# A change to a kernel

A Trainium2 kernel in raw Bass. Each change is traced through the code before it is run; then its result is given, and at the end why.

## The inputs

From the reference program:

~~~python
kernel_name = 'mk_decoder_preln_d1_seqx_r8_a9c4f9'
~~~

The reference program's inputs, by name, type and shape:

~~~text
x: float32 [32, 100, 256]
ctx_512: float32 [32, 1444, 64]
L0_attn_Wq: float32 [256, 256]
L0_attn_bq: float32 [256]
L0_attn_Wk: float32 [256, 256]
L0_attn_bk: float32 [256]
L0_attn_Wv: float32 [256, 256]
L0_attn_bv: float32 [256]
L0_attn_Wg: float32 [256, 256]
L0_attn_bg: float32 [256]
L0_attn_Wo: float32 [256, 256]
L0_attn_bo: float32 [256]
L0_attn_gn_w: float32 [256]
L0_attn_gn_b: float32 [256]
L0_attn_decay: float32 [16]
L0_xattn_Wq: float32 [2048, 256]
L0_xattn_w_kc_q: float32 [16, 128, 192]
L0_xattn_w_kc_kv: float32 [16, 128, 64]
L0_xattn_W_qr: float32 [16, 192, 64]
L0_xattn_W_kr: float32 [16, 64, 64]
L0_xattn_Wo: float32 [256, 2048]
L0_ffn_w1: float32 [704, 256]
L0_ffn_w2: float32 [704, 256]
L0_ffn_w3: float32 [256, 704]
~~~

## The kernel

This version passes the check below. Parts that the changes do not touch are left out, as marked.

~~~python
from contextlib import ExitStack
import numpy as np
import concourse.bass as bass
from concourse import mybir
F32 = mybir.dt.float32
F32R = mybir.dt.float32r
ALU = mybir.AluOpType
ACT = mybir.ActivationFunctionType
AX = mybir.AxisListType
B, S, E = 32, 100, 256
H, HD = 16, 16
L, DC = 1444, 64
# ... lines 13 to 16 left out
GB = 4
NG = B // GB
GT = GB * S
EPS = 1e-5
class Signal:
    def __init__(self, ctx, nc, name, each, credit=0):
        self.sem = ctx.enter_context(nc.semaphore(name))
        self.each, self.credit = each, credit
    def at(self, k, count):
        return k * self.each + (count + self.credit)
# ... lines 27 to 32 left out
def wait(eng, sem, value):
    if not (isinstance(value, int) and value <= 0):
        eng.wait_ge(sem, value)
class Ahead:
# ... lines 37 to 39 left out
    def tensor(self, name, shape, src):
        t = self.ctx.enter_context(self.nc.sbuf_tensor(f"{self.name}_{name}", shape, F32, side="right"))
        self.loads.append((t, src))
# ... lines 43 to 46 left out
    def wait(self, eng):
        eng.wait_ge(self.loaded, 16 * len(self.loads))
# ... lines 49 to 51 left out
        for parity in (1, 0):
            slot(i * 2 + (2 - parity), parity, True)
    slot(NG - 1, 1, False)
def is_first(k):
    return isinstance(k, int) and k == 0
# ... lines 57 to 61 left out
        for parity in (1, 0):
# ... lines 63 to 66 left out
def phase_retention(nc, d, ahead):
    with ExitStack() as ctx:
# ... lines 69 to 72 left out
        def sig(name, each, credit=0):
            return Signal(ctx, nc, "a_" + name, each, credit)
# ... lines 75 to 101 left out
        kT = sb("kT", [P, EC, GT])
# ... lines 103 to 109 left out
        den = sb("den", [S, GB, H])
# ... lines 111 to 195 left out
        def _(sp):
# ... lines 197 to 204 left out
            def slot(k, parity, more):
                if more:
                    load(k + 2, parity)
                if not is_first(k):
# ... lines 209 to 224 left out
        def _(pool):
# ... lines 226 to 235 left out
            pool.tensor_scalar(gnw[:], gnw[:], 0.5, 1.0, ALU.mult, ALU.mult).then_inc(gn_halved.sem, 1)
            pool.tensor_scalar(gnb[:], gnb[:], 0.5, 1.0, ALU.mult, ALU.mult).then_inc(gn_halved.sem, 1)
# ... lines 238 to 241 left out
            def weigh_gate(k):
                pool.wait_ge(y_ready.sem, y_ready.at(k, 0))
                pool.wait_ge(gate_ready.sem, gate_ready.at(k, 1))
                for out, t in ((gatew, gnw), (gateb, gnb)):
                    pool.tensor_tensor(out[:], gate[:], t[:].unsqueeze(1).broadcast_to([S, GB, E]),
                                       ALU.mult).then_inc(gate_weighed.sem, 1)
            def slot(k, parity, more):
                if more:
                    rows_rstd(k + 1)
                if not is_first(k):
# ... lines 252 to 255 left out
                pool.tensor_tensor(x1[:, parity], x[:, parity], bo[:].unsqueeze(1).broadcast_to([S, GB, E]),
                                   ALU.add).then_inc(res_biased.sem, 1)
# ... lines 258 to 261 left out
        def _(act):
# ... lines 263 to 272 left out
            def copy_qk(k, w):
                if w == 0:
                    wait(act, q_spread1.sem, q_spread1.at(k - 1, 1))
                else:
                    act.wait_ge(sc_filled.sem, sc_filled.at(k - 1, 16))
                for c, (dst, u) in enumerate(((qT, 2), (qT, 3)) if w == 0 else ((kT, 4), (kT, 5))):
# ... lines 279 to 295 left out
            def slot(k, parity, more):
# ... lines 297 to 309 left out
                if not is_first(k):
# ... lines 311 to 323 left out
        def _(dve):
# ... lines 325 to 330 left out
            def row_variances(k):
# ... lines 332 to 336 left out
                dve.tensor_scalar(veps[:], mv[:, :, 1], EPS, None, ALU.add).then_inc(row_veps.sem, 1)
            def normalise(k, parity, half):
                dve.wait_ge(row_rstd.sem, row_rstd.at(k, 1))
                dve.wait_ge(unit.sem, unit.at(k - 1, 2))
                for b in half:
                    dve.tensor_scalar(xn[:, b], x[:, parity, b], mv[:, b, 0:1], rstd[:, b:b + 1],
                                      ALU.subtract, ALU.mult).then_inc(xn_ready.sem, 1)
# ... lines 344 to 353 left out
            def read_vg(k, parity, b):
                u = 6 + b
                dve.wait_ge(unit.sem, unit.at(k, u + 1))
                dve.tensor_tensor(vaug[:, parity, b, :, 0:HD],
                                  ring[0:S, u % 2, 0:E].rearrange("p (h e) -> p h e", h=H),
                                  bvg[:, 0:E].rearrange("p (h e) -> p h e", h=H),
                                  ALU.add).then_inc(dve_read.sem, 1)
                dve.tensor_tensor(z[:, parity, b], ring[0:S, u % 2, E:2 * E], bvg[:, E:2 * E],
                                  ALU.add).then_inc(dve_read.sem, 1)
            def mask_scores(k, b, between={}):
                dve.wait_ge(av_filled.sem, av_filled.at(k, b - 1))
                for j in range(4):
                    dve.wait_ge(sc_filled.sem, sc_filled.at(k, 4 * b + j + 1))
                    dve.tensor_tensor(ret[:, b % 2, 4 * j:4 * j + 4],
                                      sc[0:S, j % 2, 0:GT].rearrange("p (h s) -> p h s", h=4),
                                      dmask[:, 4 * j:4 * j + 4], ALU.mult).then_inc(sc_masked.sem, 1)
# ... lines 370 to 372 left out
            def scale_attn(k, b):
                dve.wait_ge(av_turned.sem, av_turned.at(k, b + 1))
                dve.tensor_scalar(neg[:, b], turned[:, :, HD], -1.0, 1.0, ALU.mult,
                                  ALU.max).then_inc(sums_negated.sem, 1)
                dve.wait_ge(sums_negated.sem, sums_negated.at(k, b + 1))
                dve.scalar_tensor_tensor(den[:, b], turned[:, :, HD], 1.0, neg[:, b], ALU.max,
                                         ALU.max).then_inc(sums_clipped.sem, 1)
                dve.wait_ge(sums_clipped.sem, sums_clipped.at(k, b + 1))
                dve.reciprocal(rec[:, b], den[:, b]).then_inc(sums_inverted.sem, 1)
                dve.wait_ge(sums_inverted.sem, sums_inverted.at(k, b + 1))
                dve.tensor_tensor(att[:, b * H:(b + 1) * H], turned[:, :, 0:HD],
                                  rec[:, b].unsqueeze(2).broadcast_to([S, H, HD]),
                                  ALU.mult).then_inc(att_scaled.sem, 1)
            def wide(t):
                return t[:].unsqueeze(2).broadcast_to([S, GB * H, HD])
            def spread_upper(k):
                dve.wait_ge(act_read.sem, act_read.at(k, 4))
                dve.wait_ge(sc_filled.sem, sc_filled.at(k - 1, 16))
                for h in range(8):
                    cp = dve.tensor_scalar(qm[:, 1, h], qT[:, 1], headmask[:, h:h + 1], None, ALU.mult)
                cp.then_inc(q_spread1.sem, 1)
            def sum_heads(k):
                dve.wait_ge(att_scaled.sem, att_scaled.at(k, GB))
                dve.tensor_reduce(s1[:], att[:], AX.X, ALU.add).then_inc(gn_sum.sem, 1)
            def centre(k):
                dve.wait_ge(gn_sum.sem, gn_sum.at(k, 1))
                dve.tensor_scalar(mean[:], s1[:], 1.0 / HD, None, ALU.mult).then_inc(gn_mean.sem, 1)
                dve.wait_ge(gn_mean.sem, gn_mean.at(k, 1))
                dve.tensor_tensor(cent[:], att[:], wide(mean), ALU.subtract).then_inc(gn_centred.sem, 1)
            def variance(k):
                dve.wait_ge(gn_squared.sem, gn_squared.at(k, 1))
                dve.tensor_reduce(s2[:], gn[:].rearrange("p b (h e) -> p (b h) e", h=H), AX.X,
                                  ALU.add).then_inc(gn_sqsum.sem, 1)
                dve.wait_ge(gn_sqsum.sem, gn_sqsum.at(k, 1))
                dve.tensor_scalar(gveps[:], s2[:], 1.0 / HD, EPS, ALU.mult, ALU.add).then_inc(gn_veps.sem, 1)
            def scale_norm(k):
                dve.wait_ge(gn_rstd.sem, gn_rstd.at(k, 1))
                dve.tensor_tensor(gn[:].rearrange("p b (h e) -> p (b h) e", h=H), cent[:], wide(grstd),
                                  ALU.mult).then_inc(gn_scaled.sem, 1)
            def apply_gate(k):
                dve.wait_ge(gate_weighed.sem, gate_weighed.at(k, 2))
                dve.wait_ge(gn_scaled.sem, gn_scaled.at(k, 1))
                dve.tensor_tensor(gn[:], gn[:], gatew[:], ALU.mult).then_inc(gn_weighted.sem, 1)
                dve.wait_ge(gn_weighted.sem, gn_weighted.at(k, 1))
                dve.wait_ge(y_turned.sem, y_turned.at(k, 0))
                dve.tensor_tensor(y[:], gn[:], gateb[:], ALU.add).then_inc(y_ready.sem, 1)
            def make_gate(k, parity):
                dve.wait_ge(gate_tanh.sem, gate_tanh.at(k, 1))
                dve.wait_ge(gate_weighed.sem, gate_weighed.at(k, 0))
                dve.scalar_tensor_tensor(gate[:], gate[:], 1.0, z[:, parity], ALU.add,
                                         ALU.mult).then_inc(gate_ready.sem, 1)
            def add_output(k, parity, b):
# ... lines 425 to 427 left out
                dve.tensor_tensor(x1[:, parity, b], po[0:S, b % 2, 0:E], x1[:, parity, b],
                                  ALU.add).then_inc(x1_ready.sem, 1)
            def slot(k, parity, more):
                before = not is_first(k)
# ... lines 432 to 435 left out
                mask_scores(k, 2, {0: lambda: normalise(k + 1, 1 - parity, (0, 1)),
                                   1: lambda: normalise(k + 1, 1 - parity, (2, 3)),
# ... lines 438 to 464 left out
            normalise(0, 0, range(GB))
# ... lines 466 to 469 left out
            dve.tensor_tensor(dmask[:], dmask[:], causal[:].unsqueeze(1).broadcast_to([S, H, S]),
                              ALU.mult).then_inc(mask_ready.sem, 1)
# ... lines 472 to 484 left out
        def _(pe):
# ... lines 486 to 488 left out
            def ring_free(k, u):
                if u < 2:
                    pe.wait_ge(dve_read.sem, dve_read.at(k - 1, 6 + 2 * u))
                elif u < 8:
# ... lines 493 to 524 left out
            def scores(k, b, j):
                c = j // 2
                pe.wait_ge(sc_masked.sem, sc_masked.at(k, 4 * b + j - 1))
                pe.matmul(sc[0:S, j % 2, 0:GT], kT[:, c, b * S:(b + 1) * S],
# ... lines 529 to 560 left out
            def slot(k, parity, more):
                before = not is_first(k)
# ... lines 563 to 566 left out
                for b in range(GB):
                    for j in range(4):
                        scores(k, b, j)
# ... lines 570 to 630 left out
def phase_query_weights(nc, d, ahead, t):
    with ExitStack() as ctx:
# ... lines 633 to 645 left out
        def _(sp):
# ... lines 647 to 651 left out
        def _(pe):
            ahead.wait(pe)
# ... lines 654 to 669 left out
        def _(act):
# ... lines 671 to 675 left out
        def _(dve):
            for n in range(N_WC + HP):
                h, c = n // EC, n % EC
                dve.wait_ge(filled, n + 1)
                if n < N_WC:
                    dve.wait_ge(split, n + 1)
                    cols = slice(h * DQ, (h + 1) * DQ)
# ... lines 683 to 693 left out
def phase_queries(nc, d, t, ahead):
    wch, wcl, ac, cosq, sinq = (t[n] for n in ("wch", "wcl", "ac", "cosq", "sinq"))
    with ExitStack() as ctx:
# ... lines 697 to 700 left out
        def sig(name, each, credit=0):
            return Signal(ctx, nc, "q_" + name, each, credit)
# ... lines 703 to 717 left out
        kraw = sb("kraw", [LP, 2, LC, DC])
        kt1 = sb("kt1", [LP, LC, DC])
        kt2 = sb("kt2", [LP, LC, DC])
        krot = sb("krot", [LP, 2, LC, DC])
        kdiff = sb("kdiff", [LP, LC - 1, DC])
        cosk, sink = ahead[0].cosk, ahead[0].sink
        pT = ps("pT", [P, EC, 512])
        pq = ps("pq", [P, 4, 512])
        pp = ps("pp", [P, 2, 512])
        ident_loaded = sig("ident_loaded", 0)
        midtab_loaded = sig("middle_table_loaded", 0)
        constants = sig("constants_set", 0)
        x_loaded = Transfer(ctx, nc, "q_x_loaded")
        row_stats = sig("row_stats", GB)
        stats_complete = sig("row_stats_complete", 1)
        row_mv = sig("row_mean_var", GB)
        row_veps = sig("row_var_eps", 1)
        row_rstd = sig("row_rstd", 1)
        xn_ready = sig("xn_ready", GB, 2 * GB)
        xn_turned = sig("xn_turned", EC, EC)
        x_high = sig("x_high_ready", EC)
        x_low = sig("x_low_ready", EC, EC)
        q_filled = sig("q_filled", MC, 2 * MC)
        q_rotated = sig("q_outer_rotated", 2 * HP, 4)
        mid_copied = sig("q_middle_copied", HP, 2)
        mid_rotated = sig("q_middle_rotated", HP, 2)
        p_filled = sig("q_absorbed", HP, 4)
        p_high = sig("q_absorbed_high", HP)
        p_copied = sig("q_absorbed_split", HP, 2)
# ... lines 747 to 754 stand in the diff
        @block.sync
        def _(sp):
            def load(k, parity):
                sp.wait_ge(xn_ready.sem, xn_ready.at(k - 2, GB))
# ... lines 759 to 765 stand in the diff
                             ).then_inc(k_loaded[j % 2].sem, 16)
                sp.dma_start(kraw[LFULL:LP, j % 2, 0:LREST].rearrange("p c e -> p (c e)"),
                             rows[LFULL * LC:L].rearrange("(p c) e -> p (c e)", c=LREST)
                             ).then_inc(k_loaded[j % 2].sem, 16)
            def store_k(k, i):
                sp.wait_ge(k_diffed.sem, k_diffed.at(k, i + 1))
                rows = bass.ds(k * GB + i, 1)
                sp.dma_start(d["kr"][rows].rearrange("b p e -> (b p) e"),
                             krot[:, i % 2].rearrange("p c e -> p (c e)")).then_inc(k_stored[i % 2].sem, 16)
                sp.dma_start(d["kd"][rows].rearrange("b p e -> (b p) e"),
                             kdiff[:].rearrange("p c e -> p (c e)")).then_inc(k_stored[i % 2].sem, 16)
            def store(k, r):
                buf = r % 2
                sp.wait_ge(p_copied.sem, p_copied.at(k, 2 * r + 2))
                for side in range(2):
                    for name, t in (("qh", qsh), ("ql", qsl)):
                        dst = d[name][bass.ds(k * GB, GB), :, r // 2, r % 2, side * 2 * S:(side + 1) * 2 * S]
                        sp.dma_start(dst.rearrange("b e n -> e b n"),
                                     t[DC * side:DC * side + DC, buf].rearrange("e b h s -> e b (h s)").bitcast(F32)
                                     ).then_inc(stored[buf].sem, 16)
            def slot(k, parity, more):
                if not is_first(k):
                    store(k - 1, 3)
                for i in range(GB):
# ... lines 790 to 802 left out
                weights_ahead.load(sp)
            sp.wait_ge(k_zeroed.sem, 1)
            for j in range(2):
                load_k(0, j)
            load(1, 1)
            for_groups_ahead(sp, slot)
            store(NG - 1, 3)
            for buf in range(2):
                sp.wait_ge(stored[buf].sem, stored[buf].at(NG - 1, 128))
                sp.wait_ge(k_stored[buf].sem, k_stored[buf].at(NG - 1, 64))
        @block.gpsimd
        def _(pool):
            pool.memset(mhalf[:], -0.5).then_inc(constants.sem, 1)
            pool.wait_ge(constants.sem, 1)
            def rows_rstd(k):
                pool.wait_ge(row_veps.sem, row_veps.at(k, 1))
                pool.tensor_tensor(rstd[:], veps[:], mhalf[:], ALU.pow).then_inc(row_rstd.sem, 1)
            def rotate_middle(k, p):
                pool.wait_ge(mid_copied.sem, mid_copied.at(k, p + 1))
                pool.wait_ge(p_filled.sem, p_filled.at(k, p - 3))
                for i, place in enumerate((2, 5)):
                    mul = pool.tensor_tensor(
                        rot[:, p % 4, place].rearrange("e (b s) -> e b s", b=GB),
                        mid[:, p % 2, i].rearrange("e (b s) -> e b s", b=GB),
                        midtab[:, i].unsqueeze(1).broadcast_to([P, GB, S]), ALU.mult)
# ... lines 828 to 844 stand in the diff
                    if p == 1 and more:
                        rows_rstd(k + 1)
                    if p % 2 == 0:
                        rope_products(k, p // 2)
                    else:
                        rope_sum(k, p // 2)
            pool.sem_inc(mid_rotated.sem, mid_rotated.credit)
            pool.memset(kraw[:], 0.0).then_inc(k_zeroed.sem, 1)
            rows_rstd(0)
            pool.wait_ge(midtab_loaded.sem, 16)
            ahead[0].wait(pool)
            for_groups(pool, slot)
        @block.scalar
        def _(act):
            act.sem_inc(mid_copied.sem, mid_copied.credit)
            def copy_high(k, parity):
                act.wait_ge(q_filled.sem, q_filled.at(k - 2, MC))
                for c in range(EC):
                    act.wait_ge(xn_turned.sem, xn_turned.at(k, c + 1))
                    act.copy(xh[:, parity, c], pT[:, c, 0:GT]).then_inc(x_high.sem, 1)
            def copy_middle(k, p):
                m = 3 * p + 1
                act.wait_ge(mid_rotated.sem, mid_rotated.at(k, p - 1))
                act.wait_ge(q_filled.sem, q_filled.at(k, m + 1))
                for i in range(2):
# ... lines 870 to 879 left out
            def slot(k, parity, more):
                for p in range(HP):
                    copy_middle(k, p)
                    if p == 0 and not is_first(k):
# ... lines 884 to 895 left out
        def _(dve):
            for s in (xn_ready, x_low, q_rotated, p_copied):
                dve.sem_inc(s.sem, s.credit)
            def row_statistics(k, parity):
# ... lines 900 to 907 left out
                dve.tensor_scalar(veps[:], mv[:, :, 1], EPS, None, ALU.add).then_inc(row_veps.sem, 1)
            def normalise(k, parity):
                dve.wait_ge(row_rstd.sem, row_rstd.at(k, 1))
                dve.wait_ge(xn_turned.sem, xn_turned.at(k - 1, EC))
                for b in range(GB):
                    dve.tensor_scalar(xn[:, b], x[:, parity, b], mv[:, b, 0:1], rstd[:, b:b + 1],
                                      ALU.subtract, ALU.mult).then_inc(xn_ready.sem, 1)
            def split_low(k, parity):
                dve.wait_ge(q_filled.sem, q_filled.at(k - 2, MC))
                for c in range(EC):
                    dve.wait_ge(x_high.sem, x_high.at(k, c + 1))
                    dve.tensor_tensor(xl[:, parity, c], pT[:, c, 0:GT], xh[:, parity, c].bitcast(F32),
                                      ALU.subtract).then_inc(x_low.sem, 1)
            def table(t, c):
                return t[:, c].unsqueeze(1).broadcast_to([P, GB, S])
            def rotate_outer(k, p):
                dve.wait_ge(p_filled.sem, p_filled.at(k, p - 3))
                for c, first in ((0, 0), (2, 3)):
                    m = 3 * p + c
                    dve.wait_ge(q_filled.sem, q_filled.at(k, m + 1))
                    for place, tab in ((first, cosq), (first + 1, sinq)):
                        mul = dve.tensor_tensor(
                            rot[:, p % 4, place].rearrange("e (b s) -> e b s", b=GB),
                            pq[:, m % 4, 0:GT].rearrange("e (b s) -> e b s", b=GB), table(tab, c), ALU.mult)
                    mul.then_inc(q_rotated.sem, 1)
            def low_absorbed(k, p):
                buf = (p // 2) % 2
                dve.wait_ge(p_high.sem, p_high.at(k, p + 1))
# ... lines 936 to 952 stand in the diff
                        low_absorbed(k, p - 2)
                        low_absorbed(k, p - 1)
                    if p == 1 and more:
                        row_statistics(k + 1, 1 - parity)
                    if p == 3 and more:
                        normalise(k + 1, 1 - parity)
                    if p == 6 and more:
                        split_low(k + 1, 1 - parity)
            row_statistics(0, 0)
            normalise(0, 0)
            split_low(0, 0)
            for_groups(dve, slot)
            key_steps(NG - 1, GB - 1)
            low_absorbed(NG - 1, HP - 2)
            low_absorbed(NG - 1, HP - 1)
        @block.tensor
        def _(pe):
            pe.wait_ge(ident_loaded.sem, 16)
            for s in (xn_turned, q_filled, p_filled):
                pe.sem_inc(s.sem, s.credit)
            def turn_xn(k):
                pe.wait_ge(xn_ready.sem, xn_ready.at(k, GB))
                pe.wait_ge(x_low.sem, x_low.at(k - 1, EC))
                for c in range(EC):
# ... lines 977 to 979 left out
            def project(k, parity, m):
# ... lines 981 to 985 left out
                cols = slice(m * P, (m + 1) * P)
# ... lines 987 to 1000 left out
            def slot(k, parity, more):
                pe.wait_ge(x_low.sem, x_low.at(k, EC))
                for p in range(HP):
                    for c in range(3):
                        project(k, parity, 3 * p + c)
                    if p == 0 and not is_first(k):
# ... lines 1007 to 1017 left out
def layout_queries(i):
    wqr = i["L0_xattn_W_qr"]
    cols = []
    for h in range(H):
# ... lines 1022 to 1024 left out
        cols.append(wqr[h][rows].T)
# ... lines 1026 to 1034 left out
    top, bottom = slice(0, DC), slice(DC, P)
# ... lines 1036 to 1043 left out
LC = 12
LP = -(-L // LC)
LFULL = L // LC
LREST = L - LFULL * LC
# ... lines 1048 to 1059 left out
class Ring:
    def __init__(self, ctx, nc, name, units, first, last_units, last):
        self.index = {u: n for n, u in enumerate(units)}
        self.last_index = {u: n for n, u in enumerate(last_units)}
        self.last = last
# ... lines 1065 to 1069 left out
    def place(self, n, unit):
        if isinstance(n, int) and n >= self.last:
            i = self.last_index[(n,) + unit]
            return i % 2, (self.last + 2) * self.each + i // 2 + 1
        i = self.index[unit]
        return i % 2, n * self.each + (2 * self.each + i // 2 + 1)
def weights_for_cross(ctx, nc, d):
# ... lines 1077 to 1080 left out
    ahead.cosk = ahead.tensor("cosk", [LP, LC, DC], d["cosk"])
    ahead.sink = ahead.tensor("sink", [LP, LC, DC], d["sink"])
    return ahead
def phase_cross_attention(nc, d, ahead):
    with ExitStack() as ctx:
# ... lines 1086 to 1089 left out
        def sig(name, each, credit=0):
            return Signal(ctx, nc, "x_" + name, each, credit)
# ... lines 1092 to 1096 left out
        wco = sb("wco", [P, H // 2, E])
        kr = sb("kr", [LP, LC, 2, DC])
        kd = sb("kd", [LP, LC - 1, 2, DC])
        kv = sb("kv", [LP, 2, LC, DC])
        kh = sb("kh", [P, L], F32R)
        dh = sb("dh", [P, 2, L], F32R)
        dl = sb("dl", [P, 2, L], F32R)
        qm = sb("qm", [P, HALF], F32R)
        qh = sb("qh", [P, 2, HALF], F32R)
        ql = sb("ql", [P, 2, HALF], F32R)
        mx = sb("mx", [MR, 2 * MB, 3])
        negm = sb("negm", [MR, 2 * MB])
        mrow = sb("mrow", [2 * MB, MR], F32R)
        mq = sb("mq", [P, 2, MB * MR], F32R)
        prob = sb("prob", [LP, PR, QROWS])
        acc = sb("acc", [LP, 2, QROWS])
        ctxs = sb("ctxs", [P, 2, BANK])
        dens = sb("dens", [P, 2, BANK])
        few = sb("few", [S, H])
        rden = sb("rden", [P, 2, BANK])
        ctxn = sb("ctxn", [P, 2, BANK])
        xr = sb("xr", [S, 2, E])
        x2 = sb("x2", [S, 2, E])
        psc = ps("scores", [P, 2, 2, 512])
# ... lines 1121 to 1140 stand in the diff
        units = [u for own in beside for u in own]
        def made(n, u):
            if u[0] == "kT":
                return n + (2 if u[1] < 2 else 1) <= B - 1
            return n <= B - 2 or u[0] in ("out", "den")
        def made_at(n, u):
            return made(n, u) if isinstance(n, int) else True
        ends = [(n,) + u for n in (B - 2, B - 1) for u in units if made(n, u)]
        ends += [(B, "out"), (B, "den", 0), (B, "den", 1), (B + 1, "out")]
        rg = Ring(ctx, nc, "x_ring", units, [("kT", 0), ("kT", 1)], ends, B - 2)
        memset = sig("memset", 0)
        onerow_set = sig("ones_row_set", 0)
        wco_filled = sig("wco_filled", 0)
        wco_copied = sig("wco_copied", 0)
        qm_loaded = sig("qm_loaded", 32)
        q_loaded = transfer("q_loaded", 64)
        kr_loaded = sig("kr_loaded", 32)
        kd_loaded = sig("kd_loaded", 32)
        kv_loaded = transfer("kv_loaded", 16)
        xr_loaded = transfer("xr_loaded", 16, 16)
        m_stored = transfer("m_stored", 16)
        m_loaded = transfer("m_loaded", 32)
        x2_stored = transfer("x2_stored", 16, 32)
        dh_copied = sig("step_high_copied", 3, 3)
# ... lines 1165 to 1171 left out
        s_filled = sig("scores_filled", 2 * LC)
        exp_done = sig("exp_done", 2 * LC, 2)
        av_done = sig("context_added", LC, 3)
        acc_done = sig("sums_added", LC - 1, 3)
# ... lines 1176 to 1189 left out
        def _(sp):
            def load_kr(n):
                if not is_at(n, 0):
                    bank, value = rg.place(n - 2, ("dT", 0))
                    wait(sp, rg.filled[bank], value)
# ... lines 1195 to 1197 left out
            def load_kd(n):
                if not is_at(n, 0):
                    bank, value = rg.place(n - 2, ("dT", 2))
                    wait(sp, rg.filled[bank], value)
# ... lines 1202 to 1204 left out
            def load_kv(n, parity):
                wait(sp, av_done.sem, av_done.at(n - 1, 0))
# ... lines 1207 to 1211 left out
            def load_qm(n):
                if not is_at(n, 0):
                    bank, value = rg.place(n - 2, ("max", 1, MB - 1, 2))
                    wait(sp, rg.filled[bank], value)
                for j in range(2):
                    load_half(qm, "qh", n, j).then_inc(qm_loaded.sem, 16)
            def load_q(n, parity):
                wait(sp, s_filled.sem, s_filled.at(n - 1, 0))
# ... lines 1220 to 1222 left out
            def load_xr(n, parity):
                bank, value = rg.place(n, ("out",))
                wait(sp, rg.read[bank], value)
# ... lines 1226 to 1232 left out
            def load_m(n, parity):
                bank, value = rg.place(n - 1, ("mT",))
# ... lines 1235 to 1241 left out
            def invert(n):
                bank, value = rg.place(n, ("den", 1))
                sp.wait_ge(rg.read[bank], value)
                sp.dma_start(d["den"].rearrange("(s n) -> s n", s=2), dens[0:DC + 1:DC].rearrange("s j n -> s (j n)")
                             ).then_inc(den_stored.sem, 16)
                sp.wait_ge(den_stored.sem, den_stored.at(n, 16))
                sp.dma_start(few[:], d["den"].rearrange("(a b) -> a b", b=H)).then_inc(den_loaded.sem, 16)
# ... lines 1249 to 1255 left out
            def slot(n, parity):
                last = is_at(n, B - 1)
                if not last:
# ... lines 1259 to 1268 left out
                if not last and not is_at(n, B - 2):
                    load_kd(n + 2)
                invert(n)
                if not last and not is_at(n, B - 2):
                    load_qm(n + 2)
                if not last:
# ... lines 1275 to 1296 left out
        def _(pool):
# ... lines 1298 to 1305 left out
            def slot(n, parity):
                if is_at(n, -1):
                    return
                bank, value = rg.place(n - 1, ("den", 1))
                pool.wait_ge(rg.filled[bank], value)
                for c in range(1, LC):
# ... lines 1312 to 1316 left out
                    pool.tensor_tensor(acc[0:rows, parity], first, prob[0:rows, c % PR],
                                       ALU.add).then_inc(acc_done.sem, 1)
            in_turn(pool, slot)
        @block.scalar
        def _(act):
# ... lines 1322 to 1329 left out
                act.wait_ge(s_filled.sem, s_filled.at(n, 2 * c + u + 1))
                act.activation(prob[0:rows, c % PR, u * HALF:(u + 1) * HALF].rearrange("p (j s) -> p j s", j=2),
                               psc[0:rows, u, :, 0:BANK], ACT.Exp).then_inc(exp_done.sem, 1)
            def copy_keys(n, i):
                bank, value = rg.place(n, ("kT", i))
                act.wait_ge(rg.filled[bank], value)
                a, b = span[i]
                act.copy(kh[:, a:b], ring[:, bank, 0:b - a]).then_inc(rg.read[bank], 1)
            def copy_steps(n, parity, i):
                bank, value = rg.place(n, ("dT", i))
                act.wait_ge(rg.filled[bank], value)
                a, b = span[i]
                act.copy(dh[:, parity, a:b], ring[:, bank, 0:b - a]).then_inc(dh_copied.sem, 1)
            def save_den(n, j):
                wait(act, ctx_normed.sem, ctx_normed.at(n - 1, j + 1))
                bank, value = rg.place(n, ("den", j))
                act.wait_ge(rg.filled[bank], value)
                act.copy(dens[:, j], ring[:, bank, 0:BANK]).then_inc(rg.read[bank], 1)
            def save_context(n):
                act.wait_ge(av_done.sem, av_done.at(n, 0))
                act.wait_ge(ctx_normed.sem, ctx_normed.at(n - 1, 2))
                act.copy(ctxs[:], pav[:, :, 0:BANK]).then_inc(ctx_saved.sem, 1)
            def slot(n, parity):
                for c in range(LC):
                    if c == 0:
                        if made_at(n, ("kT", 2)):
                            copy_keys(n, 2)
                        if not is_at(n, -1) and not is_at(n, 0):
                            save_context(n)
                    for u in range(2):
                        if not is_at(n, -1):
                            exponentials(n, c, u)
                    for u in beside[c]:
                        if not made_at(n, u):
                            continue
                        if u[0] == "dT":
                            copy_steps(n, 1 - parity, u[1])
                        elif u[0] == "kT" and u[1] < 2:
                            copy_keys(n, u[1])
                        elif u[0] == "den":
                            save_den(n, u[1])
            for i in range(2):
                copy_keys(-2, i)
            in_turn(act, slot)
            save_context(B)
            for j in range(2):
                save_den(B, j)
        @block.vector
        def _(dve):
            ahead.wait(dve)
            def low_steps(n, parity, i):
                dve.wait_ge(dh_copied.sem, dh_copied.at(n, i + 1))
                bank, value = rg.place(n, ("dT", i))
                a, b = span[i]
                dve.tensor_tensor(dl[:, parity, a:b], ring[:, bank, 0:b - a], dh[:, parity, a:b].bitcast(F32),
                                  ALU.subtract).then_inc(rg.read[bank], 1)
            def invert(n):
                dve.wait_ge(den_loaded.sem, den_loaded.at(n, 16))
                dve.reciprocal(few[:], few[:]).then_inc(den_inverted.sem, 1)
            def normalise(n, j):
                wait(dve, ctx_saved.sem, ctx_saved.at(n, 0))
                dve.wait_ge(rden_loaded.sem, rden_loaded.at(n, 32))
                bank, value = rg.place(n, ("out",))
                dve.wait_ge(rg.filled[bank], value)
                dve.tensor_tensor(ctxn[:, j], ctxs[:, j], rden[:, j], ALU.mult).then_inc(ctx_normed.sem, 1)
            def output(n, parity):
                bank, value = rg.place(n, ("out",))
                dve.wait_ge(rg.filled[bank], value)
                wait(dve, xr_loaded.sems[parity], xr_loaded.done(n - 2, parity))
                wait(dve, x2_stored.sems[parity], x2_stored.done(n - 4, parity))
                dve.tensor_tensor(x2[:, parity], ring[0:S, bank, 0:E], xr[:, parity],
                                  ALU.add).then_inc(rg.read[bank], 1)
# ... lines 1402 to 1404 left out
                a, b = span[i]
                dve.tensor_reduce(mx[0:block_rows(r), t * MB + r, i:i + 1], ring[0:block_rows(r), bank, 0:b - a], AX.X,
                                  ALU.max).then_inc(rg.read[bank], 1)
            def turn_maxima(n):
                bank, value = rg.place(n, ("mT",))
                dve.wait_ge(rg.filled[bank], value)
                dve.tensor_copy(mrow[:], ring[0:2 * MB, bank, 0:MR]).then_inc(rg.read[bank], 1)
            def slot(n, parity):
                for c in range(LC):
                    for u in beside[c]:
                        if not made_at(n, u):
                            continue
                        if u[0] == "out":
                            output(n, parity)
                        elif u[0] == "dT":
                            low_steps(n, 1 - parity, u[1])
                        elif u[0] == "max":
                            maximum(n, u[1], u[2], u[3])
                        elif u[0] == "mT":
                            turn_maxima(n)
                    if c == LC - 2 and not is_at(n, B - 1):
                        for t in range(2):
                            bank, value = rg.place(n, ("max", t, MB - 1, 2))
                            dve.wait_ge(rg.read[bank], value)
# ... lines 1429 to 1436 stand in the diff
            dve.wait_ge(memset.sem, N_MEMSET)
            in_turn(dve, slot)
            output(B, 0)
            invert(B)
            for j in range(2):
                normalise(B, j)
            output(B + 1, 1)
        @block.tensor
        def _(pe):
            ahead.wait(pe)
            pe.sem_inc(av_done.sem, av_done.credit)
            for bank in range(2):
                pe.sem_inc(rg.filled[bank], rg.credit)
            for i in range(H // 2):
                wait(pe, wco_copied.sem, i - 1)
                h = i // 4 * 4 + (0, 2, 1, 3)[i % 4]
                for s in range(2):
                    mm = pe.matmul(ring[DC * s:DC * s + DC, i % 2, 0:E], wkc[:, h + s * (H // 2)],
                                   woT[:, h + s * (H // 2)], start=True, stop=True)
                mm.then_inc(wco_filled.sem, 1)
            pe.wait_ge(wco_copied.sem, H // 2)
            pe.wait_ge(memset.sem, N_MEMSET)
            pe.wait_ge(onerow_set.sem, 2)
            def scores(n, parity, c, u):
                rows, a = rows_of(c), start_of(c)
                cols = slice(u * BANK, (u + 1) * BANK)
                halves = [slice(DC * j, DC * j + DC) for j in range(2)]
                pe.wait_ge(exp_done.sem, exp_done.at(n, 2 * c + u - 1))
                if c == 0 and u == 0:
                    pe.wait_ge(q_loaded.sems[parity], q_loaded.done(n, parity))
                    bank, value = rg.place(n - 1, ("dT", 2))
                    pe.wait_ge(rg.read[bank], value)
                for k, q in ((dh, qh), (dl, qh), (dh, ql)):
                    last = c > 0 and q is ql
                    for j, part in enumerate(halves):
                        mm = pe.matmul(psc[0:rows, u, j, 0:BANK], k[part, parity, a:a + rows], q[part, parity, cols],
                                       start=c == 0 and k is dh and q is qh, stop=last,
                                       skip_group_check=c > 0)
                if c == 0:
                    if u == 0:
                        pe.wait_ge(m_loaded.sems[parity], m_loaded.done(n, parity))
                    for j, part in enumerate(halves):
                        mm = pe.matmul(psc[0:rows, u, j, 0:BANK], onerow[part, 0:rows], mq[part, parity, cols],
                                       start=False, stop=True)
                mm.then_inc(s_filled.sem, 1)
            def context(n, parity, c):
                rows = rows_of(c)
                pe.wait_ge(exp_done.sem, exp_done.at(n, 2 * c + 2))
                if c == 0:
                    wait(pe, ctx_saved.sem, ctx_saved.at(n, 0))
                    pe.wait_ge(kv_loaded.sems[parity], kv_loaded.done(n, parity))
                for j in range(2):
                    for s in range(2):
                        cols = slice(s * HALF + j * BANK, s * HALF + (j + 1) * BANK)
                        mm = pe.matmul(pav[DC * s:DC * s + DC, j, 0:BANK], kv[0:rows, parity, c],
                                       prob[0:rows, c % PR, cols], start=c == 0, stop=c == LC - 1)
# ... lines 1493 to 1500 left out
            def make(n, parity, u):
                bank, value = rg.place(n, u)
                wait(pe, rg.read[bank], value - 1)
                if u[0] == "kT":
# ... lines 1505 to 1508 left out
                elif u[0] == "dT":
# ... lines 1510 to 1513 left out
                elif u[0] == "den":
                    wait(pe, acc_done.sem, acc_done.at(n, 0))
                    for s in range(2):
                        cols = slice(s * HALF + u[1] * BANK, s * HALF + (u[1] + 1) * BANK)
                        mm = pe.matmul(ring[DC * s:DC * s + DC, bank, 0:BANK], ones[0:LP], acc[:, 1 - parity, cols],
                                       start=True, stop=True)
                elif u[0] == "out":
                    for h in range(H // 2):
                        if h % 4 == 0:
                            wait(pe, ctx_normed.sem, ctx_normed.at(n - 1, h // 4 + 1))
                        mm = pe.matmul(ring[0:S, bank, 0:E], ctxn[:, h // 4, (h % 4) * S:(h % 4 + 1) * S],
                                       wco[:, h], start=h == 0, stop=h == H // 2 - 1)
                elif u[0] == "max":
                    t, r, i = u[1:]
                    if r == 0 and i == 0 and t == 0:
                        pe.wait_ge(qm_loaded.sem, qm_loaded.at(n + 1, 32))
                        for k in range(3):
                            kbank, kvalue = rg.place(n - 1 if k < 2 else n, ("kT", k))
                            pe.wait_ge(rg.read[kbank], kvalue)
                    a, b = span[i]
                    part = slice(DC * t, DC * t + DC)
                    mm = pe.matmul(ring[0:block_rows(r), bank, 0:b - a], qm[part, r * MR:r * MR + block_rows(r)],
                                   kh[part, a:b], start=True, stop=True)
# ... lines 1537 to 1540 left out
            def slot(n, parity):
                for c in range(LC):
                    for u in order[c]:
                        if u[0] == "scores":
                            if not is_at(n, -1):
                                scores(n, parity, c, u[1])
                        elif u[0] == "context":
                            if is_at(n, -1) or c == 0 and is_at(n, 0):
                                continue
                            if c == 0:
                                context(n - 1, 1 - parity, LC - 1)
                            else:
                                context(n, parity, c - 1)
                        elif made_at(n, u):
                            make(n, parity, u)
            for i in range(2):
                make(-2, 0, ("kT", i))
            in_turn(pe, slot)
            context(B - 1, 1, LC - 1)
            for u in (("out",), ("den", 0), ("den", 1)):
                make(B, 0, u)
            make(B + 1, 1, ("out",))
def layout_cross(i):
# ... lines 1564 to 1566 left out
    def by_row(t):
        padded = np.concatenate([t, np.zeros((LP * LC - L, DC), np.float32)])
        out = padded[:LFULL * LC].reshape(LFULL, LC, DC)
        last = np.zeros((1, LC, DC), np.float32)
        last[0, :LREST] = t[LFULL * LC:]
        return np.ascontiguousarray(np.concatenate([out, last])).astype(np.float32)
    return {"ctx": i["ctx_512"], "cosk": by_row(cos), "sink": by_row(sin), "w_kc_kv": i["L0_xattn_w_kc_kv"],
# ... lines 1574 to 1585 left out
def phase_ffn(nc, d, ahead):
    with ExitStack() as ctx:
# ... lines 1588 to 1591 left out
        def sig(name, each, credit=0):
            return Signal(ctx, nc, "f_" + name, each, credit)
# ... lines 1594 to 1600 left out
        part = sb("part", [P, 3, 24])
# ... lines 1602 to 1649 left out
        def _(sp):
# ... lines 1651 to 1658 left out
            def slot(k, parity, more):
                if more:
                    load(k + 2, parity)
                if not is_first(k):
# ... lines 1663 to 1677 left out
        def _(pool):
# ... lines 1679 to 1686 left out
            def slot(k, parity, more):
# ... lines 1688 to 1692 left out
                pool.tensor_tensor(y[:, parity], x[:, parity], ones[0:S, 0:1].unsqueeze(2).broadcast_to([S, GB, E]),
                                   ALU.mult).then_inc(x_kept.sem, 1)
# ... lines 1695 to 1697 left out
        def _(act):
# ... lines 1699 to 1720 left out
        def _(dve):
            for s in (x_low, gated, h_low, y_ready):
                dve.sem_inc(s.sem, s.credit)
            def row_statistics(k, parity):
# ... lines 1725 to 1732 left out
                dve.tensor_scalar(veps[:], mv[:, :, 1], EPS, None, ALU.add).then_inc(row_veps.sem, 1)
            def normalise(k, parity):
                dve.wait_ge(row_rstd.sem, row_rstd.at(k, 1))
                dve.wait_ge(xn_turned.sem, xn_turned.at(k - 1, EC))
                for b in range(GB):
                    dve.tensor_scalar(xn[:, b], x[:, parity, b], mv[:, b, 0:1], rstd[:, b:b + 1],
                                      ALU.subtract, ALU.mult).then_inc(xn_ready.sem, 1)
# ... lines 1740 to 1744 left out
            def gate(k, m):
# ... lines 1746 to 1748 left out
                dve.scalar_tensor_tensor(hid[0:n, m % 2], th[0:n, m % 2], 1.0, ph[0:n, m % 2, 1, 0:GT],
                                         ALU.add, ALU.mult).then_inc(gated.sem, 1)
# ... lines 1751 to 1755 left out
            def add_output(k, parity, b):
# ... lines 1757 to 1759 left out
                dve.scalar_tensor_tensor(y[:, parity, b], po[0:S, b % 2, 0:E], 0.5, y[:, parity, b], ALU.mult,
                                         ALU.add).then_inc(y_ready.sem, 1)
            def slot(k, parity, more):
                for m in range(FC):
# ... lines 1764 to 1768 left out
                    if m == 2 and more:
                        normalise(k + 1, 1 - parity)
                    if m >= 2 and not is_first(k):
# ... lines 1772 to 1775 left out
            ahead.wait(dve)
# ... lines 1777 to 1782 left out
            for i in range(3):
                piece = 64
                if i == 2:
                    row_statistics(0, 0)
                    normalise(0, 0)
                    dve.wait_ge(loaded.sem, 16 * LOADS)
                step(dve.tensor_reduce(part[:, i, 0:sizes[i] // piece], flat[i].rearrange("p (a n) -> p a n", n=piece),
                                       AX.X, ALU.add, apply_absolute_value=True))
            dve.wait_ge(quant.sem, steps[0])
            for i in range(3):
                step(dve.tensor_reduce(total[:, i:i + 1], part[:, i, 0:sizes[i] // 64], AX.X, ALU.add))
            split_low(0, 0)
            dve.wait_ge(totals.sem, 1)
            step(dve.tensor_scalar(mean[:], po[:, 0, 0:3], 1.0 / (F * E), FW_EPS, ALU.mult, ALU.add))
            dve.wait_ge(quant.sem, steps[0])
            step(dve.tensor_scalar(thr[:], mean[:], 0.5, None, ALU.mult))
            step(dve.tensor_scalar(nthr[:], mean[:], -0.5, None, ALU.mult))
# ... lines 1800 to 1810 left out
        def _(pe):
# ... lines 1812 to 1840 left out
            ahead.wait(pe)
            turn_xn(0)
            def slot(k, parity, more):
                pe.wait_ge(x_low.sem, x_low.at(k, EC))
                for m in range(FC):
# ... lines 1846 to 1848 left out
                    if 1 <= m <= GB and not is_first(k):
# ... lines 1850 to 1860 left out
def build(nc, d):
    for name, shape in (("x1", (B, S, E)), ("x2", (B, S, E)), ("qh", (B, DC, 2, 2, BANK)), ("ql", (B, DC, 2, 2, BANK)),
                        ("kr", (B, LP, LC * DC)), ("kd", (B, LP, (LC - 1) * DC)), ("m", (2, 2 * MB, MR)),
                        ("den", (QROWS,)), ("rden", (QROWS,))):
# ... lines 1865 to 1895 left out
~~~

## The check

Each version is built for the chip and then run in the instruction-level simulator with its race detector on. The run must end, and the outputs must be finite and agree with the reference within bounds. A version can fail by a data race, a semaphore race, a deadlock, NaN or inf, wrong values, a read of memory that it has not written, or a refusal by the build. The simulator fills memory that was never written with NaN and refuses most reads of bytes that still belong to an earlier tile. The race detector takes semaphore waits and drains, with what follows from them, as order. Queue order serves between TensorE's matmuls and transposes, except in the row-tile case below; on another engine it does not order a compute instruction's write after an earlier compute instruction's read, whatever the distance. It also counts as data races, when nothing orders them, two engines on one PSUM bank and 32-partition quadrant, reads included; two matmuls from different row tiles of one tiling mode into one bank and quadrant; and two Pool instructions in which different Q7 cores both read or both write the same 16 partitions, the cores being counted from each operand's start partition. A wait on an engine's compute instruction covers its earlier compute instructions. Most reads of SBUF or PSUM bytes last written under another tensor's name are refused, padding included.

## Change 1, to the kernel above

~~~diff
--- before.py
+++ after.py
@@ -747,8 +747,8 @@
         stored = [Signal(ctx, nc, f"q_stored{i}", 128, 64) for i in range(2)]
         k_zeroed = sig("k_zeroed", 0)
         k_loaded = [Signal(ctx, nc, f"q_k_loaded{i}", 64) for i in range(2)]
-        k_terms = sig("k_terms", 3 * GB)
-        k_rotated = sig("k_rotated", GB)
+        k_terms = sig("k_terms", 4 * GB)
+        k_rotated = sig("k_rotated", 2 * GB)
         k_diffed = sig("k_diffed", GB)
         k_stored = [Signal(ctx, nc, f"q_k_stored{i}", 64) for i in range(2)]
         block = ctx.enter_context(nc.Block())
@@ -759,7 +759,7 @@
                 src = d["x1"][bass.ds(k * GB, GB)].rearrange("b s e -> s b e")
                 sp.dma_start(x[:, parity], src).then_inc(x_loaded.sems[parity], 16)
             def load_k(k, j):
-                wait(sp, k_terms.sem, k_terms.at(k, 3 * (j - 1)))
+                wait(sp, k_terms.sem, k_terms.at(k, 4 * (j - 1)))
                 rows = d["ctx"][bass.ds(k * GB + j, 1)].rearrange("b l e -> (b l) e")
                 sp.dma_start(kraw[0:LFULL, j % 2].rearrange("p c e -> p (c e)"),
                              rows[0:LFULL * LC].rearrange("(p c) e -> p (c e)", c=LC)
@@ -828,17 +828,19 @@
                 mul.then_inc(mid_rotated.sem, 1)
             def rope_products(k, i):
                 pool.wait_ge(k_loaded[i % 2].sem, k_loaded[i % 2].at(k, 32 * (i // 2 + 1)))
-                wait(pool, k_rotated.sem, k_rotated.at(k, i))
+                wait(pool, k_rotated.sem, k_rotated.at(k, 2 * i))
                 half = DC // 2
-                pool.tensor_tensor(kt1[:], kraw[:, i % 2], cosk[:], ALU.mult).then_inc(k_terms.sem, 1)
+                for part in (slice(0, LC // 2), slice(LC // 2, LC)):
+                    pool.tensor_tensor(kt1[:, part], kraw[:, i % 2, part], cosk[:, part], ALU.mult).then_inc(k_terms.sem, 1)
                 for to, frm in ((slice(0, half), slice(half, DC)), (slice(half, DC), slice(0, half))):
                     pool.tensor_tensor(kt2[:, :, to], kraw[:, i % 2, :, frm], sink[:, :, to],
                                        ALU.mult).then_inc(k_terms.sem, 1)
             def rope_sum(k, i):
-                pool.wait_ge(k_terms.sem, k_terms.at(k, 3 * (i + 1)))
+                pool.wait_ge(k_terms.sem, k_terms.at(k, 4 * (i + 1)))
                 wait(pool, k_stored[i % 2].sem, k_stored[i % 2].at(k, 32 * (i // 2)))
                 wait(pool, k_diffed.sem, k_diffed.at(k, i - 1))
-                pool.tensor_tensor(krot[:, i % 2], kt1[:], kt2[:], ALU.add).then_inc(k_rotated.sem, 1)
+                for part in (slice(0, LC // 2), slice(LC // 2, LC)):
+                    pool.tensor_tensor(krot[:, i % 2, part], kt1[:, part], kt2[:, part], ALU.add).then_inc(k_rotated.sem, 1)
             def slot(k, parity, more):
                 for p in range(HP):
                     rotate_middle(k, p)
@@ -936,17 +938,18 @@
                 dve.tensor_tensor(qsl[:, buf, :, p % 2], pp[:, p % 2, 0:GT].rearrange("e (b s) -> e b s", b=GB),
                                   qsh[:, buf, :, p % 2].bitcast(F32), ALU.subtract).then_inc(p_copied.sem, 1)
             def key_steps(k, i):
-                dve.wait_ge(k_rotated.sem, k_rotated.at(k, i + 1))
+                dve.wait_ge(k_rotated.sem, k_rotated.at(k, 2 * i + 2))
                 wait(dve, k_stored[(i + 1) % 2].sem, k_stored[(i + 1) % 2].at(k, 32 * ((i + 1) // 2)))
                 dve.tensor_tensor(kdiff[:], krot[:, i % 2, 1:LC], krot[:, i % 2, 0:LC - 1],
                                   ALU.subtract).then_inc(k_diffed.sem, 1)
             def slot(k, parity, more):
                 for p in range(HP):
                     rotate_outer(k, p)
-                    if p % 2 == 0 and p > 0:
-                        key_steps(k, p // 2 - 1)
+                    if p % 2 == 1 and p >= 3:
+                        key_steps(k, (p - 3) // 2)
+                    if p == 1 and not is_first(k):
+                        key_steps(k - 1, GB - 1)
                     if p == 0 and not is_first(k):
-                        key_steps(k - 1, GB - 1)
                         low_absorbed(k - 1, HP - 2)
                         low_absorbed(k - 1, HP - 1)
                     if p % 2 == 0 and p > 0:
@@ -1121,20 +1124,13 @@
         pav = ps("context", [P, 2, 512])
         ring = ps("ring", [P, 2, 512])
         pairs = iter([[("max", t, r, i) for t in range(2)] for r in range(MB) for i in range(3)])
-        order = []
-        for c in range(LC):
-            if c == 0:
-                order.append([("kT", 2), ("out",), ("context",), ("scores", 0), ("scores", 1), ("dT", 0), ("dT", 1)])
-                continue
-            count = 0 if c == LC - 1 else 3 if c == 1 else 2
-            own = [("scores", 0)]
-            own += next(pairs) if count > 0 else []
-            own += [("scores", 1)]
-            own += [u for _ in range(count - 1) for u in next(pairs)]
-            own += [("dT", 2)] if c == 1 else [("mT",), ("kT", 0), ("kT", 1)] if c == LC - 1 else []
-            own += [("context",)]
-            own += [("den", c - 4)] if c in (4, 5) else []
-            order.append(own)
+        order = [[("kT", 2), ("dT", 0), ("out",), ("dT", 1), ("dT", 2), ("context",), *next(pairs),
+                  ("scores", 0), ("scores", 1)]]
+        for c in range(1, LC):
+            last = c == LC - 1
+            order.append([*([] if last else next(pairs)), ("scores", 0), ("scores", 1),
+                          *([("mT",), ("kT", 0), ("kT", 1)] if last else next(pairs)), ("context",),
+                          *([("den", c - 4)] if c in (4, 5) else [])])
         assert next(pairs, None) is None
         is_unit = lambda u: u[0] not in ("scores", "context")
         beside = [[u for u in own if is_unit(u)] for own in order]
@@ -1429,8 +1425,9 @@
                         dve.tensor_reduce(negm[:], mx[:], AX.X, ALU.max, negate=True).then_inc(max_ready.sem, 1)
                     if c == 7:
                         invert(n)
-                    if c >= LC - 2:
-                        normalise(n, c - (LC - 2))
+                    if c == LC - 1:
+                        for j in range(2):
+                            normalise(n, j)
             for h in range(H // 2):
                 dve.wait_ge(wco_filled.sem, h + 1)
                 dve.tensor_copy(wco[:, h], ring[:, h % 2, 0:E]).then_inc(wco_copied.sem, 1)
~~~

### Trace

1. Hunks, in order.
 - `k_terms` goes from 3 to 4 counts per item and `k_rotated` from 1 to 2.
 - `load_k` rescales its wait on `k_terms`.
 - `rope_products` and `rope_sum` split the writes of `kt1` and `krot` at `LC // 2`, on Pool.
 - `key_steps` rescales its wait, and its calls on VectorE move from even `p` to odd `p`, one step later.
 - `order` is rebuilt, so the sequence of units through the two banks of `ring` changes: `dT` 0, 1, 2 and one `max` pair now stand at `c == 0` ahead of the scores.
 - Both `normalise(n, j)` calls now come at `c == LC - 1`.

2. Key rotation counts. An item makes two `kt1` increments and two `kt2` increments, 4 in all. `rope_sum` waits `k_terms.at(k, 4 * (i + 1))`: for k=0, i=0 that is 4, for i=3 it is 16, and the next group starts at 16. `load_k` for j=2 waits 4*(2-1)=4, which is all products of item 0, the last reader of `kraw[:, 0]`. `rope_products` waits `2 * i`, and `key_steps` waits `2 * i + 2`. Two sums per item give 2, 4, 6, 8, with `2 * GB` = 8 per group. Every count agrees.

3. Do the split slices cover their tensors? With LC=12 the parts are 0:6 and 6:12, so `kt1` and `krot` are written whole. All operands are SBUF F32 at partition 0, legal on Pool, and each Q7 core keeps its own partitions. The `kt1` overwrite waits for both earlier sums through `k_rotated.at(k, 2 * i)`. The writes to `krot` keep the same two waits, `k_stored` and `k_diffed`, ahead of both halves. This part holds.

4. Can the later `key_steps` stall Pool? VectorE now does item 3 of group k-1 at p=1, then items 0, 1, 2 at p=3, 5, 7. Pool's `rope_sum(k, i)` at p=2i+1 waits `k_diffed.at(k, i - 1)`, meaning items through i-2. For i=1 that is item 3 of the previous group, done at VectorE p=1 while Pool stands at p=3. For i=3 it is item 1, done at VectorE p=5 while Pool stands at p=7. VectorE is asked for nothing beyond what Pool has already issued: at p=1 it needs `rope_sum(k-1, 3)`, from Pool's last slot. Pool's `rows_rstd(k + 1)` at p=1 follows `row_statistics`, which comes after that `key_steps`. No cycle in these lines. The sync slot lines that call `store_k` and `load_k` are left out, so their order is not judged.

5. The tail of that phase: after the loop, `key_steps(NG - 1, GB - 1)` still runs once, and for a first group the p=1 call is skipped. Items 0 to 2 fall at p=3, 5, 7 if HP is 8, which `HP` with `H` = 16 heads and the p//2 items over GB=4 fit. Count per group is 4, matching `k_diffed`.

6. Pair count of the new `order`. The old list used 3 at c=1 and 2 at c=2..10, which is 21. The new one uses 1 at c=0 and 2 at c=1..10, again 21. The assertion `next(pairs, None) is None` passes. The units number 42 max + 3 kT + 3 dT + out + mT + 2 den = 52, even, so bank alternation is kept over slots.

7. Places in the ring. The new units of `c == 0` are kT2 (index 0, bank 0), dT0 (1, bank 1), out (2, bank 0), dT1 (3, bank 1), dT2 (4, bank 0), then the `max` pair. `make` starts with `wait(pe, rg.read[bank], value - 1)`. `place` gives i // 2 + 1 within a slot, so value - 1 demands that the previous unit of that bank has been read. Therefore dT1 may be made only after dT0's read increment.

8. Who gives dT0's read? `low_steps` on VectorE, with `.then_inc(rg.read[bank], 1)`. It first does `dve.wait_ge(dh_copied.sem, dh_copied.at(n, i + 1))`. With 3 per slot and credit 3, slot -1 asks for 1, and slot 0 asks for 4 on dT0. Only `copy_steps` of slot 0 on ScalarE, after three of slot -1, brings it to 4.

9. Where does ScalarE run that `copy_steps`? In its `slot`, at c=0: `copy_keys(n, 2)`, then `save_context(n)` unless n is -1 or 0, then `for u in range(2)` the `exponentials(n, c, u)`, and only afterwards `for u in beside[c]` with `copy_steps`. So dT0 is copied after both exponentials of c=0.

10. Slot -1: exponentials, scores and contexts are skipped on both engines, so dT0, dT1, dT2 flow and the slot can finish. The stall has to be sought at slot 0.

11. Slot 0. TensorE issues kT2, dT0 and out, subject to their own ring waits, and then reaches `make` for dT1, which needs dT0 read. VectorE holds at `dh_copied` ≥ 4. ScalarE holds in `exponentials(0, 0, 0)` at `s_filled.at(0, 1)` = 1. `s_filled` is raised only by `scores`, which TensorE has listed after dT1, dT2, the context and the `max` pair. TensorE waits for VectorE, VectorE for ScalarE, ScalarE for TensorE. Could a credit release it? `s_filled` has none, and `rg.read` must count exactly, since a spare increment would admit an overwrite. Nothing closes the cycle.

12. Did the previous order avoid this? It put `("scores", 0), ("scores", 1)` before dT0 and dT1, so ScalarE's exponentials could pass before dT1 asked for dT0's reader. The change moved the units ahead of the scores while ScalarE's slot kept the exponentials first. From slot 1 on, `save_context`, waiting for a context listed after dT1, would be a second cycle of the same kind.

13. `normalise` at c=11 for both j: `invert(n)` stays at c=7 and the readers, out of the next slot, come later. That move looks sound and is not reached in slot 0.

14. Weighing: the rotation change holds on the printed lines. The ring order yields a three-engine cycle at n=0 of the cross-attention phase on every schedule, with no earlier fault seen. The forecast is a hang.

Verdict before the run: it deadlocks (chance of passing: 4 in 100).

### Result

The version deadlocked.

~~~text
DeadlockException: Deadlock detected!
simulate(): machine quiescent with 28 timeline(s) still parked — deadlock:
  core 0 I-6192: parked on SemWait { wait: SyncWait { sync_type: semaphore, id: 191, ant_name: Some("x_ring_read0"), wait_mode: sem_ge_imm, wait_value: Some(54), wait_reg: None }, receive_overhead_ns: 0 }
  core 0 I-6513: parked on SemWait { wait: SyncWait { sync_type: semaphore, id: 221, ant_name: Some("x_exp_done"), wait_mode: sem_ge_imm, wait_value: Some(6), wait_reg: None }, receive_overhead_ns: 35 }
  core 0 I-6852: parked on SemWait { wait: SyncWait { sync_type: semaphore, id: 220, ant_name: Some("x_scores_filled"), wait_mode: sem_ge_imm, wait_value: Some(1), wait_reg: None }, receive_overhead_ns: 8 }
  core 0 I-7766: parked on SemWait { wait: SyncWait { sync_type: semaphore, id: 212, ant_name: Some("x_step_high_copied"), wait_mode: sem_ge_imm, wait_value: Some(4), wait_reg: None }, receive_overhead_ns: 7 }
[cut]
~~~

## Trying a fix

Steps 9 to 12 found it: x_scores_filled >= 1 is ScalarE in exponentials(0, 0, 0), x_step_high_copied >= 4 is VectorE in low_steps for dT0. TensorE's line is cut. ScalarE must copy all three dT units before save_context and the exponentials, as step 12's second cycle requires.

~~~diff
--- before.py
+++ after.py
@@ -1351,4 +1351,7 @@
                         if made_at(n, ("kT", 2)):
                             copy_keys(n, 2)
+                        for i in range(3):
+                            if made_at(n, ("dT", i)):
+                                copy_steps(n, 1 - parity, i)
                         if not is_at(n, -1) and not is_at(n, 0):
                             save_context(n)
@@ -1359,7 +1362,5 @@
                         if not made_at(n, u):
                             continue
-                        if u[0] == "dT":
-                            copy_steps(n, 1 - parity, u[1])
-                        elif u[0] == "kT" and u[1] < 2:
+                        if u[0] == "kT" and u[1] < 2:
                             copy_keys(n, u[1])
                         elif u[0] == "den":
~~~

ScalarE now follows TensorE's order: kT2, dT0, dT1, dT2, context, scores. VectorE can then free both banks, and dh_copied keeps 3 counts per slot. The previous slot's exponentials already waited for every score that read the overwritten half of dh. The remaining risk is a left-out sync wait or a race in a later slot that the hang hid, since the max pair at c == 0 is earlier than before. A pass is likely. Chance of passing: 86 in 100.

The patched version passed the check.

The pass confirms that the cycle is gone; the patched version was not run on a chip. The patch cures the fault and keeps every hunk. The cause says "all three dT units before save_context": the exponentials need that, but the context stands behind dT1 and dT2, which need only the reads of dT0 and out. ScalarE's `save_context` thus gives up going ahead of the copies of dT1 and dT2.

## Why change 1 failed

The rule comes from the code: each engine works through its own queue in order, and `make` starts a unit only once the previous unit of its bank has been read. Before the change, the context and both scores of `c == 0` stood ahead of dT0 and dT1, so ScalarE's late copies were safe. A chip would hang too: the Trainium skill's overview page says that engines synchronise only through semaphores.

The trace in hindsight. The forecast of a hang was right. Steps 9 and 11 decided it: `copy_steps` stood after the exponentials, and the scores stood after dT1. Both values they gave, 4 and 1, are in the message.

Step 12's second cycle, through `save_context`, was never reached by itself; the patched version does not have it, as dT0's copy now precedes that call.

Step 5 rested on a guessed HP of 8, and step 4 left the sync slot open. The patched version keeps those hunks and step 13's `normalise` move and passes, so these doubts are settled for the check, though no run tested the hunks alone.

To carry over. When units that share ring banks are moved ahead of other work in one engine's order, find the reads that must free a bank before the TensorE order can reach the work now behind those units. For each such read, list every engine that makes it or that it waits for, for dT0's read VectorE and ScalarE, and check that each engine's own order reaches its part before anything that waits on the work now behind. A read that frees a bank only for a unit after that work need not come first.
